# A change to a kernel

A Trainium2 kernel in raw Bass. Each change is traced through the code before it is run; then its result is given, and at the end why.

## The inputs

The reference program's inputs, by name, type and shape:

~~~text
x: float32 [8, 256, 256]
ctx_512: float32 [8, 120, 128]
L0_xattn_Wq: float32 [256, 256]
L0_xattn_bq: float32 [256]
L0_xattn_Wk: float32 [128, 256]
L0_xattn_bk: float32 [256]
L0_xattn_Wv: float32 [128, 256]
L0_xattn_bv: float32 [256]
L0_xattn_Wo: float32 [256, 256]
L0_xattn_bo: float32 [256]
L0_ffn_w_gate: float32 [1024, 256]
L0_ffn_w_up: float32 [1024, 256]
L0_ffn_w_down: float32 [256, 1024]
L1_xattn_ln1_g: float32 [256]
L1_xattn_ln1_b: float32 [256]
L1_xattn_ln2_g: float32 [256]
L1_xattn_ln2_b: float32 [256]
L1_xattn_a1_wq: float32 [16, 256, 32]
L1_xattn_a1_wk: float32 [16, 256, 32]
L1_xattn_a1_wv: float32 [16, 256, 32]
L1_xattn_a1_li1_w: float32 [512, 256]
L1_xattn_a1_li1_b: float32 [256]
L1_xattn_a1_lnx_g: float32 [256]
L1_xattn_a1_lnx_b: float32 [256]
L1_xattn_a1_lny_g: float32 [256]
L1_xattn_a1_lny_b: float32 [256]
L1_xattn_a1_ln3_g: float32 [256]
L1_xattn_a1_ln3_b: float32 [256]
L1_xattn_a1_li2_w: float32 [256, 1024]
L1_xattn_a1_li2_b: float32 [1024]
L1_xattn_a1_li3_w: float32 [1024, 256]
L1_xattn_a1_li3_b: float32 [256]
L1_xattn_a2_wq: float32 [16, 256, 32]
L1_xattn_a2_wk: float32 [16, 128, 32]
L1_xattn_a2_wv: float32 [16, 128, 32]
L1_xattn_a2_li1_w: float32 [512, 256]
L1_xattn_a2_li1_b: float32 [256]
L1_xattn_a2_lnx_g: float32 [256]
L1_xattn_a2_lnx_b: float32 [256]
L1_xattn_a2_lny_g: float32 [128]
L1_xattn_a2_lny_b: float32 [128]
L1_xattn_a2_ln3_g: float32 [256]
L1_xattn_a2_ln3_b: float32 [256]
L1_xattn_a2_li2_w: float32 [256, 1024]
L1_xattn_a2_li2_b: float32 [1024]
L1_xattn_a2_li3_w: float32 [1024, 256]
L1_xattn_a2_li3_b: float32 [256]
L1_ffn_W1: float32 [8, 256, 1024]
L1_ffn_W2: float32 [8, 1024, 256]
L1_ffn_Wg: float32 [256, 8]
L1_ffn_bg: float32 [8]
~~~

## The kernel

This version passes the check below. Parts that the changes do not touch are left out, as marked.

~~~python
from contextlib import ExitStack
import concourse.bass as bass
from concourse import mybir
F32 = mybir.dt.float32
BF16 = mybir.dt.bfloat16
F32R = mybir.dt.float32r
I32 = mybir.dt.int32
ALU = mybir.AluOpType
ACT = mybir.ActivationFunctionType
AX = mybir.AxisListType
P = 128
B, S, D = 8, 256, 256
C2, KV = 128, 120
HEADS = 16
D0, D1 = D // HEADS, 32
HD = HEADS * D1
INNER = 1024
E = 8
T = S // P
KC = D // P
HC = INNER // P
TILES = B * T
TOKENS = B * S
NP = B // 2
PT_TILES = 2 * T
PS = 2 * S
PS_KV = 2 * KV
EPS = 1e-5
# ... lines 29 to 34 left out
TOTAL_AT = 4
FIRST = {"L0": 0, "a1": L0_UNITS, "a2": L0_UNITS + A1_UNITS}
COUNT = {"L0": L0_UNITS, "a1": A1_UNITS, "a2": A2_UNITS}
def build(nc, ins, out):
    ctx = ExitStack()
    with ctx:
# ... lines 41 to 43 left out
        x5_all = nc.dram_tensor("x5_rows", [TOKENS, D], F32).ap()
        x_rows = ins["x"].rearrange("b s n -> (b s) n")
        out_rows = out.rearrange("b s n -> (b s) n")
        ident = sb("ident", [P, P]); identb = sb("identb", [P, P], BF16)
        strict = sb("strict", [P, P], BF16)
        onesb = sb("onesb", [P, P], BF16)
        onesf = sb("onesf", [P, P])
# ... lines 51 to 65 left out
        sel = layer("sel", [P, 2, P], F32R)
        maxT = layer("maxT", [P, S], F32R)
        max_rows = layer("max_rows", [P, T, P])
        half_ones = layer("half_ones", [P, 2, 32])
        mean_w = layer("mean_w", [P, 3]); scale_w = layer("scale_w", [P, 3]); asum = layer("asum", [P, 3])
# ... lines 71 to 76 left out
        for a in ("a1", "a2"):
# ... lines 78 to 83 left out
        BC = ["L0_xattn_bv", "L0_xattn_bo", "L1_xattn_ln1_g", "L1_xattn_ln1_b", "L1_xattn_ln2_g", "L1_xattn_ln2_b",
              "L1_xattn_a1_li1_b", "L1_xattn_a1_li3_b", "L1_xattn_a2_li1_b", "L1_xattn_a2_li3_b"]
        bvec = layer("bvec", [P, len(BC), D])
        x_all = sb("x_all", [P, TILES, D], F32, arena_mem, "right")
        y_all = sb("y_all", [P, TILES, D], F32, arena_mem, "right")
# ... lines 89 to 107 left out
        def bv(n, tiles=PT_TILES):
            return bvec[:, BC.index(n):BC.index(n) + 1, :].to_broadcast([P, tiles, D])
# ... lines 110 to 116 left out
        XHA = [view(r_a, 2048 + 1024 * k, [PT_TILES, D]) for k in range(2)]
# ... lines 118 to 122 left out
        wgT, wuT = view(r_k, 6144, [KC, INNER], BF16), view(r_k, 7168, [KC, INNER], BF16)
        wdT = view(r_v, 7168, [HC, D], BF16)
        PT = view(r_a, 0, [4, 2 * S])
        PM = view(r_a, 2048, [4, 2, P])
        MX = max_rows[:]
        OS = [view(r_a, 3328 + 1024 * k, [2, 2 * S]) for k in range(2)]
        TS = view(r_a, 5376, [2 * S])
        RT = [view(r_a, at, [2 * S]) for at in (5888, 2048)]
        XHB = view(r_a, 0, [PT_TILES, D])
        N1 = view(r_a, 1024, [PT_TILES, D], BF16)
        N1T = view(r_a, 1536, [KC, PS], BF16)
        SG = view(r_a, 2048, [2, 512])
        HH = [view(r_a, 3072 + 1024 * k, [INNER]) for k in range(2)]
        N2 = [view(r_a, 5120 + 512 * k, [INNER], BF16) for k in range(2)]
        N2T = [view(r_a, 6144 + 512 * k, [HC, P], BF16) for k in range(2)]
        XHC = [view(r_a, at, [PT_TILES, D]) for at in (7168, 0)]
# ... lines 139 to 143 left out
        XB = [view(r_a, 1024 * k, [PT_TILES, D]) for k in range(2)]
        XH3 = view(r_a, 2048, [PT_TILES, D])
        XHQ = view(r_a, 3072, [PT_TILES, D])
        FT3 = view(r_a, 4096, [KC, PS])
        FTQ = view(r_a, 5120, [KC, PS])
        CT2 = view(r_a, 6400, [B, C2])
        CYT = view(r_a, 7424, [B * KV])
        HT = view(r_k, 0, [HC, PS])
        KT2 = [view(r_v, 960 * p, [4, 2, KV]) for p in range(NP)]
        V2 = [view(r_v, 3840 + HD * b, [HD]) for b in range(B)]
        wq0, wk0, wv0 = view(r_w, 0, [KC, D]), view(r_w, 512, [D]), view(r_w, 768, [D])
        wo0 = view(r_w, 1024, [KC, D])
        W1 = {"wq": view(r_w, 1536, [KC, HD]), "wk": view(r_w, 2560, [KC, HD]), "wv": view(r_w, 3584, [KC, HD])}
        W2 = {"wq": view(r_a, 8384, [KC, HD]), "wk": view(r_a, 9408, [1, HD]), "wv": view(r_a, 9920, [1, HD])}
        LI = {"a1": dict(li1=view(r_w, 0, [4, D]), li2=view(r_w, 1024, [KC, INNER]), li3=view(r_w, 3072, [HC, D])),
              "a2": dict(li1=view(r_w, 0, [4, D]), li2=view(r_w, 1024, [KC, INNER]), li3=view(r_w, 3072, [HC, D]))}
        LN_W = 80
        NMX, RS, AM, SC, SU, SGT, SUT, SD = 320, 336, 352, 356, 360, 364, 372, 380
        LG, EQ, LMX, IDX = 384, 416, 448, 452
        AM2, SC2, SU2 = 456, 458, 460
        ST, MV, VE, RSTD, SPARE = 96, 108, 112, 114, 120
        def sm(k, at, n):
            return small[:, 256 * k + at:256 * k + at + n]
        def sa(at, n, rows=P):
            return small[0:rows, at:at + n]
        ps = ctx.enter_context(nc.psum_tensor("ps", [P, 8, 512], F32))
        def bank(h, b, n=1):
            return ps[:, 4 * h + b, :] if n == 1 else ps[:, 4 * h + b:4 * h + b + n, :]
        NAMES = ["x_loaded0", "x_loaded1", "x_loaded2", "x_loaded3", "ctx_loaded", "w0_loaded", "pv_loaded", "bv0_loaded", "bv_loaded",
                 "q_loaded0", "q_loaded1", "q_loaded2", "wo_loaded", "moe_loaded", "a1_loaded", "li_a1_loaded", "a2_loaded",
                 "ctx2_loaded", "li_a2_loaded", "x5_stored",
                 "const_ready", "masks_ready", "sel_ready", "pvT_done", "pv_ready", "bkm_ready", "vm_zeroed",
# ... lines 176 to 182 stand in the diff
                 "li1_done", "xb_ready", "yb_ready", "xh3_ready", "x3T_done", "ft3_ready", "xhq_ready", "xqT_done", "ftq_ready",
                 "r_done", "r_ready", "dn_done", "y_ready", "cxh_ready", "cyT_done", "cyT_ready", "d_lid_ready",
                 "x5_ready", "logits_done", "lg_ready", "x_pre_ready"]
        sem = {n: layer_sems.enter_context(nc.semaphore(n)) for n in NAMES}
        UNIT_OF = {}
        for a in ("L0", "a1", "a2"):
            per = COUNT[a] // B
            for i in range(COUNT[a]):
                UNIT_OF[FIRST[a] + i] = (a, i // per, i % per)
        def queries(n, j, x, t=None):
            a, b, m = UNIT_OF[n]
            q = (QT0 if a == "L0" else QT)[b // 2][32 * j:32 * j + 32]
            m = 2 * m + x if a == "a2" else m
            at = (b % 2) * S
            return q[:, m, at:at + S] if t is None else q[:, m, at + t * P:at + (t + 1) * P]
        def keys(n, j, x=None):
            a, b, m = UNIT_OF[n]
            if a == "L0":
                k = KM0[32 * j:32 * j + 32]
                return k[:, 2 * m:2 * m + 2, b, :] if x is None else k[:, 2 * m + x, b, :]
            if a == "a1":
                k = KT[b // 2][32 * j:32 * j + 32]
                at = (b % 2) * S
                return k[:, m, at:at + S] if x is None else k[:, m, at + (1 - x) * P:at + (2 - x) * P]
            return KT2[b // 2][32 * j:32 * j + 32, 2 * m + x, b % 2, :]
        def values(n, j, x):
            a, b, m = UNIT_OF[n]
            if a == "L0":
                return VM[0:KV, b, 4 * m + j, x, :]
            if a == "a1":
                return V1[b // 2][:, (b % 2) * T + 1 - x, (4 * m + j) * D1:(4 * m + j + 1) * D1]
            return V2[b][0:KV, (4 * (2 * m + x) + j) * D1:(4 * (2 * m + x) + j + 1) * D1]
        def attended_rows(n):
            a, b, m = UNIT_OF[n]
            q = slice((b % 2) * S, (b % 2 + 1) * S)
# ... lines 218 to 220 left out
            return (QT0 if a == "L0" else QT)[b // 2][:, m, q], OS[n % 2][:, 0, 0:S], RT[n % 2][:, 0:S]
        def nkeys(n):
            return P if UNIT_OF[n][0] == "a1" else KV
        def column(n, x):
            return slice(S * x, S * (x + 1)) if n is None or UNIT_OF[n][0] == "a1" else slice(PS_KV * x, PS_KV * (x + 1))
        with nc.Block() as block:
            @block.sync
            def _(sp):
# ... lines 229 to 246 left out
                def rows(name, k):
                    load(name, bvec[:, k, :], ins[BC[k]].rearrange("(a n) -> a n", a=1).to_broadcast([P, D]))
# ... lines 249 to 251 left out
                load("q_loaded0", raw[0].rearrange("p (c i) -> p c i", i=D), chunked("L0_ffn_w_gate"))
                load("q_loaded1", raw[1].rearrange("p (c i) -> p c i", i=D), chunked("L0_ffn_w_up"))
                load("q_loaded2", raw[2].rearrange("p (c i) -> p c i", i=INNER), chunked("L0_ffn_w_down"))
# ... lines 255 to 262 left out
                for n in ("li1", "li2", "li3"):
                    load("li_a1_loaded", LI["a1"][n], chunked(f"L1_xattn_a1_{n}_w"))
# ... lines 265 to 276 left out
            def _(pool):
# ... lines 278 to 283 left out
                def rstd(tiles=PT_TILES, twice=False):
# ... lines 285 to 290 left out
                    if twice:
                        link(pool.tensor_tensor(ve, v, onepe[:, 0:tiles], ALU.mult))
# ... lines 293 to 297 left out
                pool.memset(epst[:], EPS)
                pool.memset(neghalf[:], -0.5)
                pool.memset(onepe[:], 1.0 + EPS)
                pool.memset(eps2[:], EPS * EPS)
                pool.memset(neg_magic[:], -MAGIC)
                for m in (ident, identb):
                    pool.memset(m[:], 0.0)
                for m in (strict, onesb, onesf, own16):
# ... lines 306 to 309 left out
                for m in (ident, identb):
# ... lines 311 to 334 left out
                def scaled(n, count):
                    pool.wait_ge(sem["rt_ready"], count)
                    dst, o, r = attended_rows(n)
                    pool.tensor_tensor(dst, o, r, ALU.mult).then_inc(sem["oT_ready"], 1)
# ... lines 339 to 349 left out
                def causal(n, h):
                    pool.wait_ge(sem["exp_done"], 2 * n + h + 1)
                    for x in range(2):
                        q0 = S * x + (1 - x) * P
# ... lines 354 to 356 left out
                    ins_.then_inc(sem["pm_ready"], 1)
# ... lines 358 to 360 left out
                n0 = FIRST["a1"]
                for i in range(A1_UNITS):
                    causal(n0 + i, 0)
                    causal(n0 + i, 1)
                    if i % 2 == 1:
                        pool.wait_ge(sem["c_xh_ready"], i // 8 + 1)
                        add_li1(i // 2, "a1")
# ... lines 368 to 397 left out
            def _(dve):
# ... lines 399 to 419 left out
                def apply(dst, src, k, rows=P, tiles=PT_TILES):
                    dve.wait_ge(sem["rstd_ready"], k + 1)
                    for t in range(tiles):
                        ins_ = dve.tensor_scalar(dst[0:rows, t, :], src[0:rows, t, :], mean_of(k, t, rows), rstd_of(k, t, rows),
                                                 ALU.subtract, ALU.mult)
                    return ins_
                def gained(tmp, dst, src, k, n):
                    g, b = (bvec[:, BC.index(f"L1_xattn_{n}_{e}"), :] for e in ("g", "b"))
                    dve.wait_ge(sem["var_ready"], k + 1)
                    for t in range(PT_TILES):
                        ins_ = dve.scalar_tensor_tensor(tmp[:, t, :], src[:, t, :], mean_of(k, t), g, ALU.subtract, ALU.mult)
                    step(ins_)
                    dve.wait_ge(sem["rstd_ready"], k + 1)
                    for t in range(PT_TILES):
                        ins_ = dve.scalar_tensor_tensor(dst[:, t, :], tmp[:, t, :], rstd_of(k, t), b, ALU.mult, ALU.add)
# ... lines 435 to 441 left out
                for x in range(2):
                    ins_ = dve.tensor_scalar(sel[:, x, :], onesf[:], sel_col[:, x:x + 1], None, ALU.mult)
                dve.memset(MX, 0.0)
                ins_.then_inc(sem["sel_ready"], 1)
                dve.wait_ge(sem["pv_ready"], 1)
                for m in range(KC):
                    ins_ = dve.tensor_tensor(bk_mask[:, 2 * m:2 * m + 2], par_mask[:], pv("L0_xattn_bk", m).to_broadcast([P, 2]),
                                             ALU.mult)
# ... lines 450 to 469 left out
                def maxima(n):
                    nk = nkeys(n)
                    pp = 1 if nk == P else 2
                    nm = sa(NMX, 8 * pp)
                    dve.wait_ge(sem["s_done"], 4 * n + 4)
                    src = bank(n % 2, 0, 4)
                    src = src.rearrange("p j (s k) -> p j s k", s=2) if pp == 1 else \
                        src[:, :, 0:4 * KV].rearrange("p j (s k) -> p j s k", s=4)
                    step(dve.tensor_reduce(nm.rearrange("p (j s) -> p j s", j=4), src, AX.X, ALU.max, negate=True))
                    nm = nm.rearrange("p (j t s) -> p t j s", t=T, j=4)
                    m = MX.rearrange("p t (j s e) -> p t j s e", j=4, e=2)
                    high, low = m[:, :, :, 0:pp, 0], m[:, :, :, 0:pp, 1]
                    step(dve.tensor_copy(high.bitcast(F32R), nm))
                    dve.tensor_tensor(low, nm, high, ALU.subtract).then_inc(sem["max_ready"], 1)
                def normalise(n):
                    a, b, m = UNIT_OF[n]
                    w = 2 * S if a == "a2" else S
                    d = 16 if a == "L0" else 32
                    dve.wait_ge(sem["os_ready"], n + 1)
                    o, sums = OS[n % 2][:, 0, 0:w], OS[n % 2][:, 1, 0:w]
                    step(dve.transpose(TS[:, 0:w], sums))
                    rec = sa(RS, w // d)
                    step(dve.reciprocal(rec, TS[:, 0:w].rearrange("p (k d) -> p k d", d=d)[:, :, 0]))
                    if a == "a1":
                        step(dve.transpose(RT[0][:, 0:w], rec.rearrange("p (k o) -> p k o", o=1).to_broadcast([P, w // d, d])))
                        dst, o, _ = attended_rows(n)
                        dve.tensor_tensor(dst, o, RT[0][:, 0:w], ALU.mult).then_inc(sem["oT_ready"], 1)
                    else:
                        if n >= 2:
                            dve.wait_ge(sem["oT_ready"], n - 1)
                        dve.transpose(RT[n % 2][:, 0:w], rec.rearrange("p (k o) -> p k o", o=1).to_broadcast([P, w // d, d])
                                      ).then_inc(sem["rt_ready"], 1)
                def attention(a, between):
                    for i in range(COUNT[a] + 1):
                        if i < COUNT[a]:
# ... lines 505 to 511 stand in the diff
                        if i >= 1:
                            normalise(FIRST[a] + i - 1)
                        between(i)
                def rounding(i):
                    if i == 0:
                        dve.wait_ge(sem["bv_loaded"], 16 * (len(BC) - 1))
                        for n1, n3 in (("a1_li1_b", "a1_li3_b"), ("a2_li1_b", "a2_li3_b")):
                            n1, n3 = (bvec[:, BC.index("L1_xattn_" + n), :] for n in (n1, n3))
                            ins_ = dve.tensor_tensor(n3, n3, n1, ALU.subtract)
                        ins_.then_inc(sem["d_lid_ready"], 1)
                    if TOTAL_AT < i <= TOTAL_AT + 6:
                        k = (i - TOTAL_AT - 1) // 2
                        if (i - TOTAL_AT) % 2 == 1:
                            dve.tensor_scalar(raw[k], raw[k], scale_w[:, k:k + 1], MAGIC, ALU.mult, ALU.add).then_inc(sem["scaled"], 1)
                        else:
                            dve.wait_ge(sem["scaled"], k + 1)
                            dve.tensor_scalar(raw[k], raw[k], MAGIC + 1.0, MAGIC - 1.0, ALU.min, ALU.max).then_inc(sem["rounded"], 1)
                attention("L0", rounding)
                def quant_scales(src, am, su, sc):
                    step(dve.tensor_reduce(am, src, AX.X, ALU.max, apply_absolute_value=True))
                    step(dve.tensor_scalar(su, am, EPS, 1.0 / 127.0, ALU.max, ALU.mult))
                    step(dve.reciprocal(sc, su))
                def front_sum(p):
                    dve.wait_ge(sem["wo_done"], p + 1)
                    dve.wait_ge(sem["xbo_ready"], p + 1)
                    ins_ = dve.tensor_tensor(X[p].rearrange("p (k t) n -> p k (t n)", k=2), bank(1, 0, 2),
                                             X[p].rearrange("p (k t) n -> p k (t n)", k=2), ALU.add)
# ... lines 539 to 541 left out
                def front_quant(p, k):
                    step(apply(XHB, X[p], k))
                    quant_scales(XHB, sa(AM, 4), sa(SU, 4), sa(SC, 4))
                    dve.tensor_scalar(sa(SGT + 4 * (p % 2), 4), sa(SU, 4), mean_w[:, 0:1], None, ALU.mult)
                    dve.tensor_scalar(sa(SUT + 4 * (p % 2), 4), sa(SU, 4), mean_w[:, 1:2], None, ALU.mult)
                    for t in range(PT_TILES):
                        ins_ = dve.tensor_scalar(XHB[:, t, :], XHB[:, t, :], sa(SC + t, 1), MAGIC, ALU.mult, ALU.add)
                    step(ins_)
                    dve.tensor_scalar(N1, XHB, -MAGIC, 127.0, ALU.add, ALU.min).then_inc(sem["n1_ready"], 1)
                def gated(p, i):
                    g = PT_TILES * p + i
                    for j in range(2):
# ... lines 554 to 556 left out
                        dve.scalar_tensor_tensor(HH[g % 2][:, j * 512:(j + 1) * 512], bank(0, 2 * j + 1), sa(SUT + 4 * (p % 2) + i, 1), SG[:, j, :],
                                                 ALU.mult, ALU.mult).then_inc(sem["hh_done"], 1)
                    dve.wait_ge(sem["hh_done"], 2 * g + 2)
                    quant_scales(HH[g % 2], sa(AM2, 1), sa(SU2, 1), sa(SC2, 1))
                    dve.tensor_scalar(sa(SD + i, 1), sa(SU2, 1), mean_w[:, 2:3], None, ALU.mult)
                    dve.tensor_scalar(HH[g % 2], HH[g % 2], sa(SC2, 1), MAGIC, ALU.mult, ALU.add).then_inc(sem["hq_ready"], 1)
                def down_sum(p, i):
                    dve.wait_ge(sem["dn0_done"], PT_TILES * p + i + 1)
                    dve.scalar_tensor_tensor(X[p][:, i, :], bank(1, 2)[:, (i % 2) * D:(i % 2 + 1) * D], sa(SD + i, 1), X[p][:, i, :],
                                             ALU.mult, ALU.add).then_inc(sem["x3_ready"], 1)
# ... lines 567 to 595 left out
                attention("a1", lambda i: None)
                def normed_sum(i, at):
# ... lines 598 to 602 left out
                    ins_ = dve.tensor_tensor(XB[i % 2].rearrange(flat, k=2), bank(0, 0, 2), Y[i].rearrange(flat, k=2), ALU.add)
# ... lines 604 to 612 left out
                for i in range(NP + 1):
                    if i < NP:
                        normed_sum(i, 0)
                    if i >= 1:
# ... lines 617 to 620 left out
                        ins_ = dve.tensor_tensor(Y[p].rearrange(flat, k=2), bank(1, 2, 2), Y[p].rearrange(flat, k=2), ALU.add)
# ... lines 622 to 630 left out
                def choose(p):
# ... lines 632 to 635 left out
                    ins_ = (dve.tensor_tensor(lg, bank(0, 2)[:, 0:PT_TILES * E].rearrange("p (t e) -> p t e", t=PT_TILES),
# ... lines 637 to 641 left out
                    step(dve.scalar_tensor_tensor(lg, eq, float(E), eb, ALU.mult, ALU.add))
# ... lines 643 to 645 left out
                for i in range(NP + 2):
                    if i < NP:
                        normed_sum(i, NP)
                    if 1 <= i <= NP:
# ... lines 650 to 653 left out
                        ins_ = dve.tensor_tensor(X[p].rearrange(flat, k=2), bank(1, 2, 2), X[p].rearrange(flat, k=2), ALU.add)
                        ins_.then_inc(sem["x5_ready"], 1)
                        dve.wait_ge(sem["x5_ready"], p + 1)
                        k = stats(X[p])
                        if p >= 1:
                            dve.wait_ge(sem["xqT_done"], NP + p)
                        apply(XHQ, X[p], k).then_inc(sem["xhq_ready"], 1)
                    if i >= 2:
                        choose(i - 2)
            @block.scalar
            def _(act):
                act.wait_ge(sem["pvT_done"], 1)
                act.activation(pvec[:], ps[:, 7, 0:ncol], ACT.Copy).then_inc(sem["pv_ready"], 1)
                for p in range(NP):
                    act.wait_ge(sem["ctxT_done"], p + 1)
                    act.activation(CTT[:, PS_KV * p:PS_KV * (p + 1)], ps[:, 4, 0:PS_KV], ACT.Copy).then_inc(sem["ctxT_ready"], 1)
                    act.wait_ge(sem["xT_done"], p + 1)
                    act.activation(FTA[p % 2], ps[:, 0:2, :], ACT.Copy).then_inc(sem["ft_ready"], 1)
                    act.wait_ge(sem["kv0_done"], p + 1)
                    if p == 0:
                        act.wait_ge(sem["bkm_ready"], 1)
                    for m in range(2):
                        for par in range(2):
                            k = 2 * m + par
                            ins_ = act.activation(KM0[:, k, 2 * p:2 * p + 2, :],
                                                  ps[:, 5, PS_KV * m:PS_KV * (m + 1)].rearrange("p (b k) -> p b k", b=2),
                                                  ACT.Identity, bias=bk_mask[:, k:k + 1], scale=par_mask[:, par:par + 1])
                    ins_.then_inc(sem["km_ready"], 1)
                    act.wait_ge(sem["q0_done"], p + 1)
                    for m in range(KC):
                        ins_ = act.activation(QT0[p][:, m, :], ps[:, 2 + m, :], ACT.Identity, bias=pv("L0_xattn_bq", m), scale=1.0)
# ... lines 685 to 696 stand in the diff
                    w = 2 * S if UNIT_OF[n][0] == "a2" else S
                    act.wait_ge(sem["pv_done"], n + 1)
                    if n >= 2:
                        act.wait_ge(sem["oT_ready"], n - 1)
                    act.activation(OS[n % 2][:, :, 0:w], bank(n % 2, 0, 2)[:, :, 0:w], ACT.Copy).then_inc(sem["os_ready"], 1)
                def attention(a, between):
                    for i in range(COUNT[a] + 1):
                        if i < COUNT[a]:
                            max_copy(FIRST[a] + i)
                        if i >= 1:
                            out_copy(FIRST[a] + i - 1)
                        if i < COUNT[a]:
                            exponentials(FIRST[a] + i)
                        between(i)
                def ternary(i):
                    if i < 3:
                        act.wait_ge(sem[f"q_loaded{i}"], 16)
                        act.activation(tern[i], raw[i], ACT.Abs, accum_out=asum[:, i:i + 1]).then_inc(sem["wsum_ready"], 1)
                    if TOTAL_AT + 3 <= i <= TOTAL_AT + 7 and (i - TOTAL_AT) % 2 == 1:
                        k = (i - TOTAL_AT - 3) // 2
                        act.wait_ge(sem["rounded"], k + 1)
                        act.activation(tern[k], raw[k], ACT.Identity, bias=neg_magic[:], scale=1.0).then_inc(sem["tern_ready"], 1)
                attention("L0", ternary)
                for k, dst in ((0, wgT), (1, wuT)):
                    act.wait_ge(sem["ternT_done"], k + 1)
                    for i in range(KC):
                        act.activation(dst[:, i, :], ps[:, 2 * k + i, :].bitcast(BF16), ACT.Copy).then_inc(sem["ternT_ready"], 1)
                act.wait_ge(sem["ternT_done"], 3)
                for c in range(KC):
                    act.activation(wdT[:, :, c * P:(c + 1) * P], ps[:, 6 + c, :].bitcast(BF16).rearrange("p (i o) -> p i o", i=HC),
                                   ACT.Copy).then_inc(sem["ternT_ready"], 1)
                def input_copy(p):
                    act.wait_ge(sem["n1T_done"], p + 1)
                    act.activation(N1T, ps[:, 4, :].bitcast(BF16).rearrange("p (c s) -> p c s", c=KC), ACT.Copy
                                   ).then_inc(sem["n1T_ready"], 1)
                def silu(p, i):
                    g = PT_TILES * p + i
                    for j in range(2):
# ... lines 735 to 737 left out
                        act.activation(SG[:, j, :], bank(0, 2 * j), ACT.Silu, scale=sa(SGT + 4 * (p % 2) + i, 1)).then_inc(sem["silu_done"], 1)
# ... lines 739 to 742 left out
                def whole_copy(p, i):
# ... lines 744 to 747 left out
                    act.activation(N2T[g % 2], ps[:, 7, :].bitcast(BF16).rearrange("p (c s) -> p c s", c=HC), ACT.Copy
# ... lines 749 to 775 left out
                for p in range(NP):
                    for k in range(12):
# ... lines 778 to 781 left out
                        act.activation(dst, ps[:, 2 + (12 * p + k) % 6, :], ACT.Copy).then_inc(sem["c_ready"], 1)
                attention("a1", lambda i: None)
# ... lines 784 to 801 left out
                for p in range(NP):
                    for h in range(2):
                        src = piece_ready()
                        act.activation(KT2[p][:, 2 * h:2 * h + 2, :, :],
                                       src[:, 0:2 * PS_KV].rearrange("p (m b k) -> p m b k", m=2, b=2), ACT.Copy
                                       ).then_inc(sem["r_ready"], 1)
                    for b in range(2):
                        src = piece_ready()
                        act.activation(V2[2 * p + b][0:KV, :], src[0:KV, :], ACT.Copy).then_inc(sem["r_ready"], 1)
                for i in range(1, NP + 2):
                    if i <= NP:
                        ff_inputs(i - 1, 0, "a1")
# ... lines 814 to 816 left out
                    if i <= NP:
                        hidden("a1")
                    if i >= 2:
                        for m in range(4):
                            src = piece_ready()
                            act.activation(QT[i - 2][:, m, :], src, ACT.Copy).then_inc(sem["r_ready"], 1)
                attention("a2", lambda i: None)
                for i in range(1, NP + 2):
                    if i <= NP:
                        ff_inputs(i - 1, NP, "a2")
                    if i >= 2:
                        act.wait_ge(sem["xqT_done"], NP + i - 1)
                        act.activation(FTQ, ps[:, 2:4, :], ACT.Copy).then_inc(sem["ftq_ready"], 1)
# ... lines 830 to 832 left out
            def _(pe):
                pe.wait_ge(sem["const_ready"], 2)
                def transpose_rows(o, src):
                    for m in range(KC):
                        for t in range(PT_TILES):
                            ins_ = pe.transpose(o[:, m, t * P:(t + 1) * P], src[:, t, m * P:(m + 1) * P], ident[:])
                    return ins_
                def ctx_transposes(p):
# ... lines 841 to 844 left out
                    for b in range(2):
                        ins_ = pe.transpose(ps[:, 4, KV * b:KV * (b + 1)], CT[0:KV, 2 * p + b, :], ident[0:KV, 0:KV])
                    ins_.then_inc(sem["ctxT_done"], 1)
                def keys_values(p):
# ... lines 849 to 857 left out
                    for b in range(2):
                        ins_ = pe.matmul(ps[0:KV, 6, D * b:D * (b + 1)], c[:, KV * b:KV * (b + 1)], wv0, start=True, stop=True)
# ... lines 860 to 868 left out
                        pe.wait_ge(sem["q0_ready"], p)
                    for m in range(KC):
                        for c in range(KC):
                            ins_ = pe.matmul(ps[:, 2 + m, :], wq0[:, c, m * P:(m + 1) * P], FTA[p % 2][:, c, :],
                                             start=(c == 0), stop=(c == KC - 1))
                    ins_.then_inc(sem["q0_done"], 1)
                pe.wait_ge(sem["pv_loaded"], 16 * len(PP))
                pe.transpose(ps[:, 7, 0:ncol], pv_rows[0:ncol, :], ident[0:ncol, 0:ncol]).then_inc(sem["pvT_done"], 1)
                for p in range(NP):
                    ctx_transposes(p)
                    x_transposes(p)
                    keys_values(p)
                    first_queries(p)
                def scores(n):
                    a, b, m = UNIT_OF[n]
                    if n >= 2:
                        pe.wait_ge(sem["os_ready"], n - 1)
                    for t in range(T):
                        for j in range(4):
                            o = bank(n % 2, j)
                            if a == "a2":
                                for x in range(2):
                                    at = 2 * KV * t + KV * x
                                    ins_ = pe.matmul(o[:, at:at + KV], queries(n, j, x, t), keys(n, j, x), start=True, stop=True,
                                                     tile_position=(32 * j, 0))
                            else:
                                ins_ = pe.matmul(o[:, column(n, t)], queries(n, j, 0, t), keys(n, j), start=True, stop=True,
                                                 tile_position=(32 * j, 0))
# ... lines 897 to 924 stand in the diff
                    a = UNIT_OF[n][0]
                    for h in range(2):
                        pe.wait_ge(sem["exp_done"], 2 * n + h + 1)
                        for x in range(2):
                            ones = half_ones[0:KV, x, :] if a == "L0" else onesf[0:nkeys(n), 0:32]
                            at = S * x if a == "a2" else 0
                            for j in (2 * h, 2 * h + 1):
                                pe.matmul(bank(n % 2, 1)[32 * j:32 * j + 32, at:at + S], ones, weights_of(n, j, x),
                                          start=(a == "a2" or x == 0), stop=(a == "a2" or x == 1), tile_position=(0, 32 * j))
                def weighted(n):
                    a = UNIT_OF[n][0]
                    o = bank(n % 2, 0)
                    if a == "a1":
                        for x, q0, masked, start, stop in ((0, P, 1, True, True), (0, 0, 0, True, False), (1, 0, 1, False, True)):
                            if masked:
                                pe.wait_ge(sem["pm_ready"], 2 * (n - FIRST["a1"]) + 2)
                            for j in range(4):
                                p = PM[:, j, x, :] if masked else weights_of(n, j, x)[:, q0:q0 + P]
                                ins_ = pe.matmul(o[32 * j:32 * j + 32, q0:q0 + P], values(n, j, x), p, start=start, stop=stop,
                                                 tile_position=(0, 32 * j))
                    else:
                        for x in range(2):
                            at = S * x if a == "a2" else 0
                            for j in range(4):
                                ins_ = pe.matmul(o[32 * j:32 * j + 32, at:at + S], values(n, j, x), weights_of(n, j, x),
                                                 start=(a == "a2" or x == 0), stop=(a == "a2" or x == 1), tile_position=(0, 32 * j))
                    ins_.then_inc(sem["pv_done"], 1)
                def attention(a):
                    n0, n1 = FIRST[a], FIRST[a] + COUNT[a]
                    for n in range(n0, n1 + 1):
                        if n < n1:
# ... lines 956 to 969 stand in the diff
                pe.wait_ge(sem["pv_ready"], 1)
                pe.wait_ge(sem["sel_ready"], 1)
                attention("L0")
                def project_rows(o, src, w, chunks):
                    for t in range(PT_TILES):
                        for c in range(chunks):
                            ins_ = pe.matmul(o[:, t // 2, (t % 2) * D:(t % 2 + 1) * D], src[:, c, t * P:(t + 1) * P], w[:, c, :],
                                             start=(c == 0), stop=(c == chunks - 1))
                    return ins_
                def output(p):
                    if p >= 1:
                        pe.wait_ge(sem["wo_used"], p)
                    pe.wait_ge(sem["oT_ready"], 4 * p + 4)
                    project_rows(bank(1, 0, 2), QT0[p], wo0, KC).then_inc(sem["wo_done"], 1)
                def input_transposes(p):
                    pe.wait_ge(sem["n1_ready"], p + 1)
                    o = ps[:, 4, :].bitcast(BF16)
                    for m in range(KC):
                        for t in range(PT_TILES):
                            ins_ = pe.transpose(o[:, m * PS + t * P:m * PS + (t + 1) * P], N1[:, t, m * P:(m + 1) * P], identb[:])
                    ins_.then_inc(sem["n1T_done"], 1)
                def gate_up(p, i):
                    g = PT_TILES * p + i
                    if i == 0:
                        pe.wait_ge(sem["n1T_ready"], p + 1)
                    for j in range(2):
                        if g >= 1:
                            pe.wait_ge(sem["hh_done"], 2 * g + j - 1)
                        for k, w in enumerate((wgT, wuT)):
                            for c in range(KC):
                                ins_ = pe.matmul(bank(0, 2 * j + k), N1T[:, c, i * P:(i + 1) * P], w[:, c, j * 512:(j + 1) * 512],
# ... lines 1001 to 1011 left out
                def down(p, i):
# ... lines 1013 to 1016 left out
                    for c in range(HC):
                        ins_ = pe.matmul(bank(1, 2)[:, (i % 2) * D:(i % 2 + 1) * D], N2T[g % 2][:, c, :], wdT[:, c, :],
# ... lines 1019 to 1021 left out
                pe.wait_ge(sem["os_ready"], L0_UNITS)
                output(0)
                for k in range(2):
                    pe.wait_ge(sem["tern_ready"], k + 1)
                    t_k = tern[k].rearrange("p (c i) -> p c i", i=D)
# ... lines 1027 to 1031 left out
                t_d = tern[2].rearrange("p (c i) -> p c i", i=INNER)
# ... lines 1033 to 1091 left out
                attention("a1")
# ... lines 1093 to 1099 left out
                def attended(p, a):
                    at = 0 if a == "a1" else NP
# ... lines 1102 to 1104 left out
                    pe.wait_ge(sem["oT_ready"], FIRST[a] + per * (p + 1))
# ... lines 1106 to 1109 left out
                def up(p, a):
                    pe.wait_ge(sem["ft3_ready"], (0 if a == "a1" else NP) + p + 1)
# ... lines 1112 to 1116 left out
                def ff_down(p, a):
                    if p >= 1:
                        pe.wait_ge(sem["y_ready" if a == "a1" else "x5_ready"], p)
# ... lines 1120 to 1123 left out
                pe.wait_ge(sem["os_ready"], L0_UNITS + A1_UNITS)
                attended(0, "a1")
                pe.wait_ge(sem["cxh_ready"], 1)
                for p in range(NP):
                    if p >= 2:
                        pe.wait_ge(sem["cyT_ready"], p - 1)
                    for b in range(2):
                        ins_ = pe.transpose(ps[:, 2 + p % 2, KV * b:KV * (b + 1)], CT2[0:KV, 2 * p + b, :], ident[0:KV, 0:KV])
# ... lines 1132 to 1147 left out
                for i in range(1, NP + 2):
                    if i <= NP:
                        ff_transposes(i - 1, 0)
                    if i < NP:
                        attended(i, "a1")
# ... lines 1153 to 1156 left out
                    if i <= NP:
                        up(i - 1, "a1")
                        hidden_at["a1", i - 1] = pieces
                        if i == NP:
                            ff_down(i - 1, "a1")
# ... lines 1162 to 1168 left out
                    if i < NP:
                        ff_down(i - 1, "a1")
# ... lines 1171 to 1174 left out
                pe.wait_ge(sem["os_ready"], L0_UNITS + A1_UNITS + A2_UNITS)
# ... lines 1176 to 1242 left out
        W1B = [sb(f"w1_unit{k}", [P, KC, INNER]) for k in range(2)]
        W2B = [sb(f"w2_unit{k}", [P, HC, D]) for k in range(2)]
        RB = [sb(f"rows_unit{k}", [P, T, D]) for k in range(2)]
        XR = [sb(f"rows_kept_unit{k}", [P, T, D]) for k in range(2)]
        XHB = [sb(f"xhat_unit{k}", [P, T, D]) for k in range(2)]
        ZB = [sb(f"z_unit{k}", [P, T, D]) for k in range(2)]
# ... lines 1249 to 1257 left out
        with nc.Block() as block:
# ... lines 1259 to 1273 left out
            def _(dve):
# ... lines 1275 to 1288 left out
                step(dve.tensor_scalar(seven[0], incl[:, TILES - 1, :], 1.0 / UNIT, (UNIT - 1.0) / UNIT - 0.5 + 0.25 / UNIT,
                                       ALU.mult, ALU.add))
# ... lines 1291 to 1304 left out
                step(dve.tensor_scalar(seven[1], seven[0], float(UNIT), None, ALU.mult))
# ... lines 1306 to 1309 left out
                step(dve.tensor_tensor(tot[5], tot[5], onehot[:], ALU.mult))
                step(dve.tensor_reduce(pos, tot[5], AX.X, ALU.add))
                step(dve.tensor_scalar(block_of, pos, 1.0 / P, 0.5 / P - 0.5, ALU.mult, ALU.add))
                step(dve.tensor_scalar(block_of, block_of, MAGIC, None, ALU.add))
                step(dve.tensor_scalar(block_of, block_of, -MAGIC, None, ALU.add))
                step(dve.scalar_tensor_tensor(lane_of, block_of, -float(P), pos, ALU.mult, ALU.add))
# ... lines 1316 to 1320 left out
                dve.tensor_scalar(blocks[:, :, 0, :], hit, own_no, None, ALU.mult)
                dve.tensor_tensor(blocks[:, :, 1, :], hit, tile_no, ALU.mult)
                dve.tensor_tensor(lanes, each(lane_no, P), spread(lane_of, P), ALU.is_equal).then_inc(onehots_ready, 1)
                dve.wait_ge(ids_done, 1)
                step(dve.tensor_scalar(slot_id, ps[:, 2, BLOCKS:2 * BLOCKS], float(P), float(PAD_ID), ALU.mult, ALU.add))
# ... lines 1326 to 1360 left out
        W1H, W1L = parts("w1", [P, KC, INNER])
        W2H, W2L = parts("w2", [P, HC, D])
        FTH, FTL = parts("feat", [P, KC, UNIT])
        HTH, HTL = parts("hidden", [P, HC, UNIT])
        with nc.Block() as block:
# ... lines 1366 to 1431 left out
            def _(dve):
# ... lines 1433 to 1435 left out
                def normalise(n, k):
                    wait(dve, "rows_loaded", k, (n + 1) * 16 * T)
                    for t in range(T):
                        ins_ = dve.bn_stats(sm(k, ST + 6 * t, 6), RB[k][:, t, 0:D])
# ... lines 1440 to 1446 left out
                    for t in range(T):
                        ins_ = dve.tensor_scalar(XHB[k][:, t, :], RB[k][:, t, 0:D], sm(k, MV + 2 * t, 1), sm(k, RSTD + t, 1),
                                                 ALU.subtract, ALU.mult)
                    ins_.then_inc(es["e_xhat_ready", k], 1)
                def feature_major(n, k):
                    wait(dve, "e_xhatT_done", k, n + 1)
                    flat = "p c s -> p (c s)"
                    link(dve.tensor_copy(FTH[k][:].rearrange(flat), bank(k, 3)), n, k, 2)
                    dve.tensor_tensor(FTL[k][:].rearrange(flat), bank(k, 3), FTH[k][:].bitcast(F32).rearrange(flat), ALU.subtract
# ... lines 1456 to 1466 left out
                def result(n, k):
# ... lines 1468 to 1471 left out
                    dve.tensor_tensor(ZB[k][:], bank(k, 0, 2)[:, :, 0:D], XR[k][:, :, 0:D], ALU.add).then_inc(es["z_ready", k], 1)
# ... lines 1473 to 1490 left out
            def _(act):
                def gelu(n, k, b):
                    wait(act, "e_h_done", k, n * 4 + b + 1)
                    for o in (HTB[k], HTH[k]):
                        ins_ = act.activation(o[:, 2 * b:2 * b + 2, :].rearrange("p c s -> p (c s)"), bank(k, b),
                                              ACT.Gelu_apprx_tanh)
                    ins_.then_inc(es["e_gelu_done", k], 1)
                def high1(n, k, c, first=False):
# ... lines 1499 to 1501 left out
                    act.activation(W1H[k][:, c, :], W1B[k][:, c, :], ACT.Copy).then_inc(es["hi_ready", k], 1)
                def high2(n, k, first=False):
# ... lines 1504 to 1506 left out
                    for c in (slice(0, HC // 2), slice(HC // 2, HC)):
                        act.activation(W2H[k][:, c, :], W2B[k][:, c, :], ACT.Copy).then_inc(es["hi_ready", k], 1)
                def keep_rows(n, k, first=False):
# ... lines 1510 to 1512 left out
                    act.activation(XR[k][:], RB[k][:], ACT.Copy).then_inc(es["rows_kept", k], 1)
# ... lines 1514 to 1533 left out
            def _(pe):
# ... lines 1535 to 1539 left out
                def transposes(n, k):
                    wait(pe, "e_xhat_ready", k, n + 1)
                    for m in range(KC):
                        for t in range(T):
                            ins_ = pe.transpose(bank(k, 3)[:, m * UNIT + t * P:m * UNIT + (t + 1) * P],
                                                XHB[k][:, t, m * P:(m + 1) * P], ident[:])
                    ins_.then_inc(es["e_xhatT_done", k], 1)
                def up(n, k):
                    wait(pe, "lo1_ready", k, n + 1)
                    wait(pe, "e_featT_ready", k, n + 1)
                    for b in range(4):
                        for m in (2 * b, 2 * b + 1):
                            for c in range(KC):
                                ins_ = product(bank(k, b)[:, (m % 2) * UNIT:(m % 2 + 1) * UNIT],
# ... lines 1554 to 1556 left out
                def down(n, k):
                    wait(pe, "lo2_ready", k, n + 1)
                    for c in range(HC):
                        if c in (0, 4, 6):
                            wait(pe, "h_split", k, n * 4 + (2 if c == 0 else c // 2 + 1))
                        for t in range(T):
                            ins_ = product(bank(k, t)[:, 0:D], [x[:, c, t * P:(t + 1) * P] for x in (HTH[k], HTL[k])],
# ... lines 1564 to 1572 left out
def kernel(**inputs):
# ... lines 1574 to 1583 left out
    out = nc.dram_tensor("out_0", (B, S, D), F32, kind="ExternalOutput").ap()
# ... lines 1585 to 1587 left out
~~~

## The check

Each version is built for the chip and then run in the instruction-level simulator with its race detector on. The run must end, and the outputs must be finite and agree with the reference within bounds. A version can fail by a data race, a semaphore race, a deadlock, NaN or inf, wrong values, a read of memory that it has not written, or a refusal by the build. The simulator fills memory that was never written with NaN and refuses most reads of bytes that still belong to an earlier tile.

## Change 1, to the kernel above

~~~diff
--- before.py
+++ after.py
@@ -176,7 +176,7 @@
                  "dve_chain", "pool_chain", "var_ready", "rstd_ready",
                  "ctxT_done", "ctxT_ready", "kv0_done", "km_ready", "vm_ready", "xh_ready", "xT_done", "ft_ready", "q0_done", "q0_ready",
                  "wsum_ready", "wtot_done", "wtot_used", "scaled", "rounded", "tern_ready", "ternT_done", "ternT_ready",
-                 "s_done", "max_ready", "maxT_done", "maxT_ready", "z_done", "exp_done", "pm_ready", "pv_done", "os_ready", "rt_ready", "oT_ready",
+                 "s_done", "max_ready", "maxT_done", "maxT_ready", "z_done0", "z_done1", "exp_done", "pm_ready", "pv_done", "os_ready", "rt_ready", "oT_ready",
                  "xbo_ready", "wo_done", "wo_used", "n1_ready", "n1T_done", "n1T_ready", "gu_done", "silu_done", "hh_done",
                  "hq_ready", "n2_ready", "n2T_done", "n2T_ready", "dn0_done", "x3_ready",
                  "c_xh_ready", "c_xT_done", "c_ftx_ready", "c_fty_ready", "c_done", "c_ready", "y_li1_ready",
@@ -505,7 +505,7 @@
                             maxima(FIRST[a] + i)
                         if FIRST[a] + i == TOTAL_AT:
                             dve.wait_ge(sem["wtot_done"], 1)
-                            dve.tensor_scalar(mean_w[:], bank(TOTAL_AT % 2, 0)[:, S:S + 3], 1.0 / (INNER * D), EPS, ALU.mult, ALU.max
+                            dve.tensor_scalar(mean_w[:], bank((TOTAL_AT + 1) % 2, 2)[:, S:S + 3], 1.0 / (INNER * D), EPS, ALU.mult, ALU.max
                                               ).then_inc(sem["wtot_used"], 1)
                             dve.wait_ge(sem["wtot_used"], 1)
                             step(dve.reciprocal(scale_w[:], mean_w[:]))
@@ -685,12 +685,12 @@
                     ins_.then_inc(sem["q0_ready"], 1)
                 def max_copy(n):
                     act.wait_ge(sem["maxT_done"], n + 1)
-                    act.activation(maxT[:], bank(n % 2, 0)[:, 0:S], ACT.Copy).then_inc(sem["maxT_ready"], 1)
+                    act.activation(maxT[:], bank((n + 1) % 2, 2)[:, 0:S], ACT.Copy).then_inc(sem["maxT_ready"], 1)
                 def exponentials(n):
                     nk = nkeys(n)
                     scale = float(D0) ** -0.5 if UNIT_OF[n][0] == "L0" else float(D1) ** -0.5
-                    act.wait_ge(sem["z_done"], 4 * n + 4)
                     for x in range(2):
+                        act.wait_ge(sem[f"z_done{x}"], 2 * n + 2)
                         act.activation(PT[0:nk, 2 * x:2 * x + 2, :], bank(n % 2, 2 * x, 2)[0:nk], ACT.Exp, scale=scale
                                        ).then_inc(sem["exp_done"], 1)
                 def out_copy(n):
@@ -897,28 +897,33 @@
                             if t == 1:
                                 ins_.then_inc(sem["s_done"], 1)
                 def max_transposes(n):
+                    o = bank((n + 1) % 2, 2)
                     pe.wait_ge(sem["max_ready"], n + 1)
                     for t in range(T):
-                        ins_ = pe.transpose(bank(n % 2, 0)[:, t * P:(t + 1) * P], MX[:, t, :], ident[:])
+                        ins_ = pe.transpose(o[:, t * P:(t + 1) * P], MX[:, t, :], ident[:])
                     ins_.then_inc(sem["maxT_done"], 1)
                     if n == TOTAL_AT:
                         pe.wait_ge(sem["wsum_ready"], 3)
                         pe.wait_ge(sem["maxT_ready"], n + 1)
-                        pe.matmul(bank(n % 2, 0)[:, S:S + 3], onesf[:], asum[:], start=True, stop=True).then_inc(sem["wtot_done"], 1)
-                        pe.wait_ge(sem["wtot_used"], 1)
-                def shifted_scores(n):
-                    a, b, m = UNIT_OF[n]
+                        pe.matmul(o[:, S:S + 3], onesf[:], asum[:], start=True, stop=True).then_inc(sem["wtot_done"], 1)
+                def key_scores(n):
+                    nk = nkeys(n)
+                    for x in range(2):
+                        for j in range(4):
+                            pe.matmul(bank(n % 2, j)[0:nk, column(None, x)], keys(n, j, x), queries(n, j, x), start=(x == 0), stop=False,
+                                      tile_position=(32 * j, 0))
+                def shifts(n):
+                    a = UNIT_OF[n][0]
                     nk = nkeys(n)
                     pe.wait_ge(sem["maxT_ready"], n + 1)
-                    for x in range(2):
-                        for j in range(4):
-                            pe.matmul(bank(n % 2, j)[0:nk, column(None, x)], keys(n, j, x), queries(n, j, x), start=True, stop=False,
-                                      tile_position=(32 * j, 0))
-                        for j in range(4):
-                            ins_ = pe.matmul(bank(n % 2, j)[0:nk, column(None, x)], sel[32 * j:32 * j + 32, 0 if a == "a1" else x, 0:nk],
-                                             maxT[32 * j:32 * j + 32, :], start=False, stop=True, tile_position=(32 * j, 0))
-                            if x == 1:
-                                ins_.then_inc(sem["z_done"], 1)
+                    for h in range(2):
+                        for x in range(2):
+                            for j in (2 * h, 2 * h + 1):
+                                ins_ = pe.matmul(bank(n % 2, j)[0:nk, column(None, x)],
+                                                 sel[32 * j:32 * j + 32, 0 if a == "a1" else x, 0:nk],
+                                                 maxT[32 * j:32 * j + 32, :], start=False, stop=(x == 1), tile_position=(32 * j, 0))
+                                if x == 1:
+                                    ins_.then_inc(sem[f"z_done{h}"], 1)
                 def weights_of(n, j, x):
                     return PT[0:nkeys(n), j, S * x:S * (x + 1)]
                 def sums(n):
@@ -956,14 +961,13 @@
                             scores(n)
                         if n > n0:
                             sums(n - 1)
-                            if a != "a1":
-                                weighted(n - 1)
-                        if n < n1:
-                            max_transposes(n)
-                        if n > n0 and a == "a1":
                             weighted(n - 1)
                         if n < n1:
-                            shifted_scores(n)
+                            if n == TOTAL_AT + 1:
+                                pe.wait_ge(sem["wtot_used"], 1)
+                            max_transposes(n)
+                            key_scores(n)
+                            shifts(n)
                 pe.wait_ge(sem["q0_ready"], NP)
                 pe.wait_ge(sem["km_ready"], NP)
                 pe.wait_ge(sem["vm_ready"], NP)
~~~

### Trace

**Step 1. The hunks in order.**
- NAMES: `z_done` is replaced by `z_done0` and `z_done1`.
- DVE at TOTAL_AT: `mean_w` reads `bank((TOTAL_AT + 1) % 2, 2)[:, S:S + 3]`, which is ps bank 6, instead of `bank(0, 0)`.
- ACT `max_copy(n)`: reads `bank((n + 1) % 2, 2)`. `exponentials`: one wait per half, `z_done{x}` at 2n+2.
- PE `max_transposes`: output moves to slot 2 of the other half. The total matmul goes there too, and its `wtot_used` wait leaves this function.
- PE `shifted_scores` is split into `key_scores` (start only at x == 0, stop False) and `shifts` (by h, increments `z_done{h}`).
- PE loop: `weighted(n - 1)` precedes `max_transposes(n)` for all kinds. The `wtot_used` wait now sits at n == TOTAL_AT + 1, after `scores(n)`.

**Step 2. Semaphore counts.** `shifts(n)` increments `z_done0` for j = 0, 1 at x == 1 and `z_done1` for j = 2, 3. After unit n each holds 2n+2: 2 at n=0, 10 at n=4, 128 at n=63 (16 + 32 + 16 units). The ACT waits ask for exactly these. All increments come from PE, whose matmuls complete in program order, and no printed line still uses `z_done`. The counts agree.

**Step 3. Does start only at x == 0 lose data?** `column(None, x)` is 0:256 and 256:512. The first matmul in each bank clears the written bits of the whole bank over the quadrants it writes. The x=1 matmul covers the same nk rows, finds clear bits and overwrites. The shifts then find set bits in both halves and add. The Trainium skill's PSUM page states this rule: the clear covers the 2 KiB bank by the written quadrants, and a matmul without the flag overwrites where the bit is clear. Each j is a row tile with its own bank, so two row tiles do not share one. The values hold.

**Step 4. Can halves collide?** `exponentials` x=0 reads banks 0 and 1 of the half after `z_done0`. PE then writes only banks 2 and 3 for h=1. `sums(n)` h=0 writes bank 1 after `exp_done` 2n+1, when the first ACTIVATE has finished. `sums` h=1 waits 2n+2, and `weighted` on bank 0 follows. No overlap there.

**Step 5. Is slot 2 of the other half free at `max_transposes(n)`?** For n=1 the target is bank 2, last holding z of unit 0. `sums(0)` waited `exp_done` ≥ 2, so ACT has read it. The same holds in the middle and at the last unit. `out_copy(n - 1)` reads slots 0 and 1 only. For n=0 the target is bank 6, used by `keys_values`; the waits `vm_ready`, `km_ready` and `q0_ready` at NP precede. For the first units of a1 and a2 the preceding waits on bank 6 stand partly in left-out lines, so nothing is concluded from them.

**Step 6. Next writer of the transposed maxima.** `scores(n + 1)` writes slots 0 to 3 of half (n+1)%2, so it overwrites the slot `max_copy(n)` reads. PE reaches it after `shifts(n)`, which waits `maxT_ready` ≥ n+1. That increment is on the copying ACTIVATE. This read is ordered.

**Step 7. `key_scores` before `maxT_ready`.** It overwrites the raw scores of unit n that DVE reduces. PE has already waited `max_ready` n+1, and `maxima` increments that after the chained reduction. Ordered. `maxT` is rewritten only after `maxT_done` n+1, behind the PE reads of unit n-1.

**Step 8. Moving `weighted` in a1.** For unit n-1 it waits `pm_ready`, which Pool's `causal(n - 1)` gives after `exp_done` of unit n-1. ACT issues those exponentials before `max_copy(n)`. The printed part shows no cycle; some Pool lines are left out.

**Step 9. Who orders the total in bank 6 against its next writer?** At n=4 PE issues `pe.matmul(o[:, S:S + 3], onesf[:], asum[:], ...)` into bank 6, columns 256 to 258, and increments `wtot_done`. DVE, after `maxima(4)`, waits for it and reads `bank((TOTAL_AT + 1) % 2, 2)[:, S:S + 3]`, then increments `wtot_used`. PE continues with `key_scores(4)` and `shifts(4)`, whose wait `maxT_ready` ≥ 5 is already met. Then n=5 starts with `scores(5)`.

`scores(5)` writes `bank(1, j)` for j = 0..3, so j=2 is bank 6. Unit 5 is L0, with `column(5, 1)` = 240:480, which contains columns 256:259. The only wait inside is `pe.wait_ge(sem["os_ready"], n - 1)`, here ≥ 4. The new wait `if n == TOTAL_AT + 1: pe.wait_ge(sem["wtot_used"], 1)` stands after `scores(5)`, `sums(4)` and `weighted(4)`. It guards `max_transposes(5)`, which writes bank 2 and not bank 6.

**Step 10. Does `os_ready` ≥ 4 imply the DVE read?** The fourth increment is ACT's `out_copy(3)`. It waits `pv_done` ≥ 4 and `oT_ready` ≥ 2. The first is PE work of unit 3. The second needs units 0 and 1 normalised, which DVE does in iterations 1 and 2, before its iteration 4. ACT's `max_copy(4)` before it waits only `maxT_done` ≥ 5. `normalise(3)` comes after the total's read on DVE, but `out_copy(3)` does not need it. `exp_done` of unit 4 needs DVE's `maxima(4)` through `max_ready`, but not the total's read, which comes after it. No chain leads from the DVE read to `scores(5)`.

**Step 11. Was it ordered before?** The removed lines waited `wtot_used` right after the matmul, before any further PE work. The replacement comes one write too late. In time DVE probably reads before PE has run the 16 matmuls between, so values may be right; yet a late DVE would meet PE in bank 6, a collision as well as an overwrite.

**Step 12. Weighing.** Flags, counts, half-splits and the maxima's slot hold. The one fault is the unordered pair: DVE's `mean_w` read of bank 6 against PE's `scores(5)` write to the same columns. It causes no deadlock, since DVE needs only `wtot_done`. The forecast is a data race reported at unit 5.

Verdict before the run: it fails with a data race (chance of passing: 6 in 100).

### Result

The version failed with a data race.

~~~text
PsumBankConflict: PSUM bank conflict (core 0): PE WRITE(ps) and the earlier DVE READ(ps) both use PSUM bank 6, partitions 0-31, and nothing orders them: the earlier instruction is DVE instruction #90 and engine PE is only synchronized with DVE instructions through #89.
Prior Instruction I-891 : DVE TensorScalarPtr wait:S[wtot_done]>=1 out=[dt.float32@mean_w_set:[[3, 128], [1, 3]]] in=[dt.float32@ps_set+3328:[[4096, 128], [1, 3]], 0.000003814697265625, 0.00001] op0=AluOpType.mult reverse0=False op1=AluOpType.max reverse1=False apply_transpose=False is_tensor_scalar_addr=False is_scalar_tensor_tensor=False is_tensor_tensor_scan=False negate_second_output=False  update:S[wtot_used]++1
Current Instruction I-4236 :  PE Matmult out=[dt.float32@ps_set+3072:[[4096, 128], [1, 240]]] in=[dt.float32@r_k_set+526448:[[8192, 32], [960, 2], [1, 120]], dt.float32@r_v_set+526848:[[8192, 32], [1, 128]]] start_tensor_calc=True stop_tensor_calc=True tile_size=(32, 128) tile_position=(64, 0) 
~~~

## Trying a fix

Step 9 found it: `bank(1, 2)` of `scores(5)` is bank 6 (`tile_position=(64, 0)`, columns 0:240), and DVE #90 (I-891) reads 256:259 there. The `wtot_used` wait must precede `scores(n)`; DVE needs nothing later from PE to reach it.

~~~diff
--- before.py
+++ after.py
@@ -959,4 +959,6 @@
                     for n in range(n0, n1 + 1):
                         if n < n1:
+                            if n == TOTAL_AT + 1:
+                                pe.wait_ge(sem["wtot_used"], 1)
                             scores(n)
                         if n > n0:
@@ -964,6 +966,4 @@
                             weighted(n - 1)
                         if n < n1:
-                            if n == TOTAL_AT + 1:
-                                pe.wait_ge(sem["wtot_used"], 1)
                             max_transposes(n)
                             key_scores(n)
~~~

PE passes `wtot_used` only after the DVE read completes, so every bank 6 write of unit 5 follows it. DVE needs only `scores(4)` and the total matmul, both issued earlier, so no deadlock arises. No count changes. The remaining risk is a fault that the first one hid: bank 6 at the first unit of a1 or a2, or the earlier `weighted` against Pool's left-out lines. DVE's `max_ready` and the query copies probably cover those. Chance of passing: 88 in 100.

The patched version passed the check.

The pass confirms that moving the `wtot_used` wait above `scores(n)` removes the race; the patched version was not run on a chip. The patch cures the fault and keeps the change's other edits. At n = 5, `scores(5)`, `sums(4)` and `weighted(4)` no longer overlap DVE's read; a wait directly before the first bank 6 matmul of `scores(5)` would be enough. "DVE needs only `scores(4)` and the total matmul" is false: `normalise(2)` also needs `os_ready` ≥ 3. That is no deadlock, since `scores(4)` already waited for the same count. The doubts about a1, a2 and Pool guessed at left-out lines.

## Why change 1 failed

The rule is about bank and partitions, not columns: the PSUM page of the Trainium skill says that two engines must not use one bank and quadrant at once, whatever the address. Before the change, `pe.wait_ge(sem["wtot_used"], 1)` directly after the total's matmul held back all later PE work. A chip lacks the order too: an overlap raises `PSUM_COLLISION` and can spoil the read. The sixteen matmuls between the total and `scores(5)` give no order.

The trace in hindsight. The forecast before the first run was right, and by the right cause. Steps 9 and 10 decided it and hold. The counts hold when redone: 2, 10 and 128 for each `z_done`, and sixteen matmuls between the total and `scores(5)`. Step 12 stresses the same columns, which the t = 1 write reaches; the reported pair is the earlier t = 0 write, in the same bank only. Steps 5 and 8 leaned partly on left-out lines; the patched version's pass settles both doubts for the checker alone.

To carry over. When a PSUM result moves to another bank, or the writer's wait for its reader moves down the writer's loop, list every write to the new bank between the result and the wait, and compare by bank and quadrant, not by columns.
